# A change to a kernel

A Trainium2 kernel in raw Bass. Each change is traced through the code before it is run; then its result is given, and at the end why.

## The inputs

From the reference program:

~~~python
kernel_name = 'mk_conv_attn_hybrid_d2_conv_nchw512_r2_a7524b'
~~~

The reference program's inputs, by name, type and shape:

~~~text
x: float32 [2, 256, 32, 32]
L0_conv_norm_w: float32 [256]
L0_conv_norm_b: float32 [256]
L0_conv_wq: float32 [256, 256]
L0_conv_bq: float32 [256]
L0_conv_wk: float32 [256, 256]
L0_conv_bk: float32 [256]
L0_conv_wv: float32 [256, 256]
L0_conv_bv: float32 [256]
L0_conv_wp: float32 [256, 256]
L0_conv_bp: float32 [256]
L1_attn_Wq: float32 [256, 256]
L1_attn_bq: float32 [256]
L1_attn_Wk: float32 [256, 256]
L1_attn_bk: float32 [256]
L1_attn_Wv: float32 [256, 256]
L1_attn_bv: float32 [256]
L1_attn_Wo: float32 [256, 256]
L1_attn_bo: float32 [256]
L1_ffn_Wg: float32 [256, 8]
L1_ffn_bg: float32 [8]
L1_ffn_W1: float32 [8, 256, 384]
L1_ffn_b1: float32 [8, 384]
L1_ffn_W2: float32 [8, 384, 256]
L1_ffn_b2: float32 [8, 256]
~~~

## The kernel

This version passes the check below. Parts that the changes do not touch are left out, as marked.

~~~python
from contextlib import ExitStack
import numpy as np
import concourse.bass as bass
from concourse import mybir
ALU = mybir.AluOpType
ACT = mybir.ActivationFunctionType
AX_X = mybir.AxisListType.X
F32 = mybir.dt.float32
F16 = mybir.dt.float16
U32 = mybir.dt.uint32
U8 = mybir.dt.uint8
P = 128
B = 2
C = 256
CC = C // P
N = 1024
NT = N // P
HALF = N // 2
QUARTER = N // 4
HEADS = 8
BH = B * HEADS
# ... lines 22 to 28 left out
TT = T // P
TILES = 2 * TT + E - 1
# ... lines 31 to 39 left out
def dft_constants():
    k = np.arange(P)
    def rows(freq, length, last):
# ... lines 43 to 51 left out
    o0, io0 = rows(1 + 2 * k, HALF, False)
    o1, io1 = rows(1 + 2 * (k + P), HALF, False)
    e, ie = rows(2 + 4 * k, QUARTER, False)
    z, iz = rows(4 * k, QUARTER, True)
# ... lines 56 to 84 left out
def conv_attn_moe_kernel(nc, g, out):
    with ExitStack() as ctx:
        def sb(name, shape, dt=F32):
            return ctx.enter_context(nc.sbuf_tensor(name, shape, dt))
        def sem(name):
            return ctx.enter_context(nc.semaphore(name))
# ... lines 91 to 98 left out
        ps = ctx.enter_context(nc.psum_tensor("ps", [P, 8, 512], F32))
        psS = ps[:, 0:2, :].rearrange("p a n -> p (a n)")
        psV = ps[:, 2:6, :].rearrange("p a n -> p (a n)").rearrange("p (j c) -> p j c", c=C)
# ... lines 102 to 106 left out
        ident, blockdiag = const[:, 0:P], const[:, P:2 * P]
# ... lines 108 to 166 left out
        CROSS_PARTS = (((0, 2), (2, 4)), ((0, 2), (2, 3), (3, 4)))
# ... lines 168 to 222 left out
        def bank(f):
            return ps[:, bank_of(f), :]
# ... lines 225 to 228 left out
        filled, v_taken, a_taken, high_made = sem("filled"), sem("v_taken"), sem("a_taken"), sem("high_made")
        sums_full, sums_taken = sem("sums_full"), sem("sums_taken")
# ... lines 231 to 234 left out
        s_full, s_exp = sem("s_full"), sem("s_exp")
        x_in = [sem(f"x_in{q}") for q in range(B * CC)]
        w_in, aw_in, small_in, late_in, const_in, fwd_in = sem("w_in"), sem("aw_in"), sem("small_in"), sem("late_in"), sem("const_in"), sem("fwd_in")
        inv32_in = sem("inv32_in")
        rows_ready, mean_ready, spread_ready, affine_ready = sem("rows_ready"), sem("mean_ready"), sem("spread_ready"), sem("affine_ready")
        h32_ready, h0_high, h0_low, h1_high, h1_low = sem("h32_ready"), sem("h0_high"), sem("h0_low"), sem("h1_high"), sem("h1_low")
        bias_ready, p_high, p_low, u_ready = sem("bias_ready"), sem("p_high"), sem("p_low"), sem("u_ready")
        var_ready, rstd_ready, xf32_ready, xf_high, xf_ready = (sem(n) for n in ("var_ready", "rstd_ready", "xf32_ready", "xf_high", "xf_ready"))
        spec_ready, peak_ready, exp_ready, weight_ready = (sem(n) for n in ("spec_ready", "peak_ready", "exp_ready", "weight_ready"))
        y_ready, cx_half = [sem(f"y_ready{b}") for b in range(B)], sem("cx_half")
        shift_ready = sem("shift_ready")
        yn_ready, biased = sem("yn_ready"), sem("biased")
        even_ready = sem("even_ready")
        crossed = sem("crossed")
        v_step = sem("v_step")
        root_ready = sem("root_ready")
        out_sem = sem("out_sem")
        consts_made = sem("consts_made")
        ACTV = nc.scalar.activation
        V, PL, PE = nc.vector, nc.gpsimd, nc.tensor
# ... lines 255 to 259 left out
        before, all_ones = (const16[:, k * P:(k + 1) * P] for k in range(2))
# ... lines 261 to 280 left out
        gt = small_b[:, P:P + 4 * TT].rearrange("p (k j) -> p k j", k=4)
        cum = small_b[:, P + 4 * TT:P + 4 * TT + 4 * E].rearrange("p (k e) -> p k e", k=4)
        rt = view(work, 0, [5, TT * E], F32)
        oh = view(work, 3, [3, TT * E], F16)
        oh32 = view(work, 4, [2, TT * E], F32)
        slot = view(work, 5, [3, 2 * TT], F32)
        slot16 = view(work, 5.375, [2, 2 * TT], F16)
        slot_u = view(work, 5.5, [3, 2 * TT], F32).bitcast(U32)
        onehot_p = view(tiles, 8, [P, 2 * TT], F16)
        hot = view(tiles, 5, [TILES, 2 * TT], F16)
        onehot_t = view(tiles, 0, [TILES, 2 * TT], F16)
        pf, at_row = view(work, 6, [5, TILES], F32), view(work, 7.75, [3, TILES], F32)
        idx = sb("idx", [P, 2, TILES], U32)
        ended = view(work, 7, [TILES * E], F16)
        gx = view(late, 0, [6, C], F32)
        hf = view(late, 6, [3, HC * P], F32)
        xT = view(late, 11, [2, 2, CC * P], F16)
        ysb = view(late, 17, [4, C], F32)
        psx = [ps[:, 0, 0:CC * P], ps[:, 1, 0:CC * P]]
        psh = [ps[:, 2, 0:HC * P], ps[:, 3, 0:HC * P]]
        psy = [ps[:, 4, 0:C], ps[:, 5, 0:C]]
        ygot = [view(tiles, 0, [TT, C], F32), view(work, 0, [TT, C], F32)]
        outT = view(l0, 32, [B * CC, N], F32)
        tt = t1.rearrange("p b j c -> p (b j) c")
        wg_in, ffn_in, b1_in, b2_in = sem("wg_in"), sem("ffn_in"), sem("b1_in"), sem("b2_in")
        stage_in, we_high, we_low = [sem(f"stage_in{i}") for i in range(3)], sem("we_high"), sem("we_low")
        w2_in, row_out = sem("w2_in"), sem("row_out")
        gate_ready, gexp_ready, choice_ready, perm_part, idx_ready, where_ready = (
            sem(n) for n in ("gate_ready", "gexp_ready", "choice_ready", "perm_part", "idx_ready", "where_ready"))
        gates_ready = sem("gates_ready")
        OUT_PAIRS = ((0, 1), (2, 3), (4, 5), (6,), (7,))
        hot_weighed = sem("hot_weighed")
        gathered = [sem(f"gathered{k}") for k in range(6)]
        scattered = [sem(f"scattered{k}") for k in range(4)]
# ... lines 315 to 321 stand in the diff
            return ps[:, n, :].rearrange("p (k t) -> p k t", k=CC)
        block = ctx.enter_context(nc.Block())
        @block.sync
        def _(sp):
            for b in range(B):
                for k in range(CC):
                    sp.dma_start(x_sb[b][:, k, :], g["x"][b].rearrange("(k p) a b -> k p (a b)", p=P)[k]).then_inc(x_in[b * CC + k], 16)
                if b == 0:
                    sp.dma_start(const[:, :], g["const_f32"]).then_inc(const_in, 16)
                    for n, name in enumerate(["L0_conv_norm_w", "L0_conv_norm_b", "L0_conv_bq", "L0_conv_bk", "L0_conv_bv"]):
                        sp.dma_start(cols[:, n, :], g[name].rearrange("(k p) -> p k", p=P), allow_slow_non_contiguous=True).then_inc(small_in, 16)
            for i, name in enumerate(["fwd_hi", "fwd_lo"]):
                sp.dma_start(fwd[i][:, :], g[name]).then_inc(fwd_in, 16)
            sp.dma_start(wg_sb[:, :, :], g["L1_ffn_Wg"].rearrange("(k p) e -> p k e", p=P)).then_inc(wg_in, 16)
            sp.dma_start(inv32[:, :], g["inv_f32"]).then_inc(inv32_in, 16)
            sp.wait_ge(sums_full, B * NT)
            for e in range(E):
                sp.dma_start(b1_sb[:, E - 1 - e, :], g["L1_ffn_b1"][e].rearrange("(k p) -> p k", p=P), allow_slow_non_contiguous=True).then_inc(b1_in, 16)
            def first_load(e):
                if e >= 3:
                    sp.wait_ge(we_low, e - 2)
                sp.dma_start(stage[e % 3].rearrange("p (k h) -> p k h", k=CC),
                             g["L1_ffn_W1"][e].rearrange("(k p) h -> p k h", p=P)).then_inc(stage_in[e % 3], 16)
            def second_load(e):
                sp.dma_start(experts[:, E - 1 - e, CC * H:].rearrange("p (k h) -> p k h", k=HC),
                             g["L1_ffn_W2"][e].rearrange("(k p) h -> p k h", p=P)).then_inc(w2_in, 16)
            for e in range(3):
                first_load(e)
            for e in range(4):
                second_load(e)
            sp.wait_ge(u_ready, B * NT)
            sp.dma_start(const16, g["const_f16"]).then_inc(ffn_in, 16)
            sp.dma_start(route_f32, g["route_f32"]).then_inc(ffn_in, 16)
            for e in range(3, 8):
                first_load(e)
            for e in range(4, 8):
                second_load(e)
            sp.wait_ge(spec_ready, B)
            for e in range(E):
                sp.dma_start(b2_all[:, E - 1 - e, :], g["L1_ffn_b2"][e].partition_broadcast(P)).then_inc(b2_in, 16)
            wait_taken(sp, FIRST["I1"] + 3)
            sp.dma_start(numbers, g["numbers_f16"]).then_inc(ffn_in, 16)
            for b in range(B):
                sp.wait_ge(yn_ready, b + 1)
                sp.dma_start(xrows.rearrange("(p j) c -> p j c", p=P)[:, b * NT:(b + 1) * NT, :], yn[b][:, :, :]).then_inc(row_out, 16)
            for c in range(2):
                for k in range(4):
                    sp.wait_ge(scattered[k], 16 * len(range(k, TILES - 1 + c, 4)))
                for q in range(8):
                    sp.dma_start(ygot[c][:, 2 * q:2 * q + 2, :],
# ... lines 372 to 380 stand in the diff
        def _(pool):
            PL.memset(half_neg[:, :], -0.5).then_inc(consts_made, 1)
            PL.memset(mean_of_all[:, :], 1.0 / C).then_inc(consts_made, 1)
            pool.dma_start(bp_all[:, :], g["L0_conv_bp"].partition_broadcast(P)).then_inc(late_in, 16)
            pool.dma_start(bo_all[:, :], g["L1_attn_bo"].partition_broadcast(P)).then_inc(late_in, 16)
            pool.dma_start(bg_all[:, :], g["L1_ffn_bg"].partition_broadcast(P)).then_inc(late_in, 16)
            for n, name in enumerate(["bq", "bk", "bv"]):
                pool.dma_start(qkv_row[:, n * C:(n + 1) * C], g[f"L1_attn_{name}"].rearrange("(a n) -> a n", a=1)).then_inc(late_in, 16)
            pool.wait_ge(consts_made, 2)
            def group_root(b):
                wait_taken(pool, fills(f"gn{b}")[1])
                PL.tensor_tensor(gn[:, 3, b * CC:(b + 1) * CC], gn[:, 5, b * CC:(b + 1) * CC], half_neg[:, 0:CC], ALU.pow).then_inc(root_ready, 1)
            group_root(0)
            pool.wait_ge(h0_high, 1)
            PL.tensor_tensor(h[0][1][:, 0, :], h32[:, 0, :], h[0][0][:, 0, :], ALU.subtract).then_inc(h0_low, 1)
            def rstd(n, b, js=slice(0, NT)):
                pool.wait_ge(var_ready, n + 1)
                PL.tensor_tensor(trs[b][:, 1, js], trs[b][:, 0, js], half_neg[:, js], ALU.pow).then_inc(rstd_ready, 1)
            for n in range(B * NT):
                if n in (4, 5):
                    k = n - 4
                    pool.wait_ge(h1_high, k + 1)
                    PL.tensor_tensor(h[1][1][:, k, :], h32[:, k, :], h[1][0][:, k, :], ALU.subtract).then_inc(h1_low, 1)
                for half in range(2):
                    s = slice(half * HALF, (half + 1) * HALF)
                    pool.wait_ge(p_high, 2 * n + half + 1)
                    if n >= 2:
                        pool.wait_ge(sums_full, n - 1)
                    PL.tensor_tensor(Pt[1][:, n % 2, s], prob[:, n % 2, s], Pt[0][:, n % 2, s], ALU.subtract).then_inc(p_low, 1)
                if n == 1:
                    group_root(1)
                if n == 9:
                    rstd(0, 0)
            def cross_products(b):
                for first, last in CROSS_PARTS[b]:
                    wait_taken(pool, fills(f"Q{b}")[4 * last - 2])
                    a = slice(first, last)
# ... lines 418 to 423 left out
            rstd(3, 1, slice(0, NT // 2))
            rstd(4, 1, slice(NT // 2, NT))
            pool.wait_ge(row_out, 16 * B)
            pool.wait_ge(idx_ready, 1)
            for i in range(TILES + 7):
# ... lines 429 to 435 left out
                if s >= 0:
                    pool.wait_ge(y_taken, s + 1)
                    pool.indirect_dma_start(yrows, bass.IndirectOffsetOnAxis(idx[:, 1, s:s + 1], 0), ysb[:, s % 4, :], None).then_inc(scattered[s % 4], 16)
        @block.scalar
        def _(act):
# ... lines 441 to 446 left out
            def make_high(f, dst, src, **kw):
                act.wait_ge(filled, f + 1)
                ACTV(dst, src, ACT.Identity, **kw).then_inc(high_made, 1)
            def take(f, dst, src, **kw):
                act.wait_ge(filled, f + 1)
                ACTV(dst, src, ACT.Identity, **kw).then_inc(a_taken, 1)
# ... lines 453 to 455 left out
            def normalise(b):
# ... lines 457 to 459 left out
                for k in range(CC):
                    q = b * CC + k
                    ACTV(h32[:, k, :], x_sb[b][:, k, :], ACT.Identity, bias=gn[:, 7, q:q + 1],
                         scale=gn[:, 6, q:q + 1]).then_inc(h32_ready, 1)
# ... lines 464 to 472 left out
            def xf_hi(b):
                for i, part in enumerate((slice(0, 4), slice(4, 8))):
                    act.wait_ge(xf32_ready, 2 * b + i + 1)
                    ACTV(xf[0][:, part, :], xf32[b][:, part, :], ACT.Identity).then_inc(xf_high, 1)
# ... lines 477 to 483 left out
            def delays():
                act.wait_ge(peak_ready, 1)
                ACTV(dspace[2][0:BH, :], dspace[0][0:BH, :], ACT.Exp, bias=top[:, 16:17], scale=1.0 / (N * DK)).then_inc(exp_ready, 1)
            def first_high(e):
# ... lines 488 to 490 left out
                ACTV(first_16[:, E - 1 - e, 0:CC * H], stage[e % 3], ACT.Identity).then_inc(we_high, 1)
            def even_copies(b):
                if b:
                    act.wait_ge(y_ready[b], 2)
                for m in range(CC):
                    f = fills(f"I{b}")[m]
                    act.wait_ge(filled, f + 1)
                    ACTV(ehalf[b][:, m, 0:QUARTER], bank(f)[:, QUARTER:512], ACT.Identity).then_inc(even_ready, 1)
            def normal_rows(b):
                act.wait_ge(shift_ready, b + 1)
                for j in range(NT):
                    if b and j == NT // 2:
                        act.wait_ge(shift_ready, b + 2)
                    last = ACTV(yn[b][:, j, :], t1[:, b, j, :], ACT.Identity, bias=trs[b][:, 2, j:j + 1], scale=trs[b][:, 1, j:j + 1])
# ... lines 505 to 511 left out
            make_high(f, A[0].rearrange("p k c -> p (k c)"), bank(f), scale=ATT_SCALE)
# ... lines 513 to 516 left out
            for n in range(B * NT):
# ... lines 518 to 530 left out
                for half in range(2):
                    s = slice(half * HALF, (half + 1) * HALF)
                    ACTV(prob[:, n % 2, s], psS[:, s], ACT.Exp, bias=sm[:, 2, n:n + 1], accum_out=part[:, half, n:n + 1]).then_inc(s_exp, 1)
                if n >= 2:
                    act.wait_ge(sums_full, n - 1)
                for half in range(2):
                    s = slice(half * HALF, (half + 1) * HALF)
                    act.wait_ge(s_exp, 2 * n + half + 1)
                    ACTV(Pt[0][:, n % 2, s], prob[:, n % 2, s], ACT.Identity).then_inc(p_high, 1)
                if n == 2:
                    normalise(1)
                if n in (3, 4):
                    act.wait_ge(h32_ready, CC + n - 2)
                    ACTV(h[1][0][:, n - 3, :], h32[:, n - 3, :], ACT.Identity).then_inc(h1_high, 1)
# ... lines 545 to 555 left out
            first_high(3)
            take_qkv(1, range(5, 7))
            first_high(4)
            take_qkv(1, range(7, NT))
            turned_tokens(1)
            for e in range(5, E):
                first_high(e)
            delays()
            even_copies(0)
            even_copies(1)
            normal_rows(0)
            normal_rows(1)
            act.wait_ge(gate_ready, 1)
            ACTV(gt[:, 1, :], gt[:, 0, :], ACT.Exp).then_inc(gexp_ready, 1)
            ACTV(part[:, 0, 0:1], half_neg[:, 0:1], ACT.Gelu)
            act.wait_ge(b1_in, 16 * E)
            act.wait_ge(where_ready, 1)
            for i in range(TILES + 1):
                if i < TILES:
                    act.wait_ge(x_turned, i + 1)
                    if i >= 2:
                        act.wait_ge(hid_full, i - 1)
                    ACTV(xT[:, i % 2, 0, :], psx[i % 2], ACT.Identity).then_inc(x_high_made, 1)
                s = i - 1
                if s < 0:
                    continue
                expert = act.value_load(where[0:1, s:s + 1], min_val=0, max_val=E - 1)
                act.wait_ge(hid_full, s + 1)
                if s >= 3:
                    act.wait_ge(y_full, s - 2)
                for m in range(HC):
                    last = ACTV(hf[:, s % 3, m * P:(m + 1) * P], psh[s % 2][:, m * P:(m + 1) * P], ACT.Gelu,
# ... lines 588 to 596 stand in the diff
            def step(ins):
                steps[0] += 1
                ins.then_inc(v_step, 1)
                dve.wait_ge(v_step, steps[0])
            def full(f):
                dve.wait_ge(filled, f + 1)
            def low(f, dst, src, hi, scalar=1.0, op0=ALU.mult):
                full(f)
                dve.wait_ge(high_made, high_count(f))
                V.scalar_tensor_tensor(out=dst, in0=src, scalar=scalar, in1=hi, op0=op0, op1=ALU.subtract).then_inc(v_taken, 1)
            V.memset(ones[:, :], 1.0)
            step(V.memset(dc_row[:, :], 0.0))
            V.memset(dc_row[:, 0:1], float(N)).then_inc(rows_ready, 1)
            def channel_stats(b):
                for q in range(b * CC, (b + 1) * CC):
                    dve.wait_ge(x_in[q], 16)
                    for s in range(2):
                        last = V.bn_stats(bn[:, q, s, :], x_sb[b][:, q % CC, s * 512:(s + 1) * 512])
                    step(last)
                    last = V.bn_aggr(mv[:, q, :], bn[:, q, :, :].rearrange("p a b -> p (a b)"))
                last.then_inc(mean_ready, 1)
            def group_mean(b):
                q = slice(b * CC, (b + 1) * CC)
                f = fills(f"gn{b}")[0]
                full(f)
                V.tensor_copy(gn[:, 1, q], bank(f)[:, 0:CC]).then_inc(v_taken, 1)
                wait_taken(dve, f)
                step(V.tensor_tensor(gn[:, 2, q], mv[:, q, 0], gn[:, 1, q], ALU.subtract))
                step(V.tensor_tensor(gn[:, 4, q], gn[:, 2, q], gn[:, 2, q], ALU.mult))
                V.tensor_tensor(gn[:, 4, q], gn[:, 4, q], mv[:, q, 1], ALU.add).then_inc(spread_ready, 1)
            def group_affine(b):
                q = slice(b * CC, (b + 1) * CC)
# ... lines 629 to 671 left out
            def z_low(b, m, halves=range(2)):
                for half in halves:
                    f = FIRST[f"G{b}_{m}"] + half
                    s = slice(half * 512, (half + 1) * 512)
# ... lines 676 to 720 left out
            def token_shift(n, b, js=slice(0, NT)):
# ... lines 722 to 734 left out
            def xf_low(b):
                for i, part in enumerate((slice(0, 4), slice(4, 8))):
                    dve.wait_ge(xf_high, 2 * b + i + 1)
                    V.tensor_tensor(xf[1][:, part, :], xf32[b][:, part, :], xf[0][:, part, :], ALU.subtract).then_inc(xf_ready, 1)
            def x_low(b, m, parts=range(2)):
                for k in parts:
                    f = FIRST[f"D{b}_{m}"] + k
                    s = slice(k * 512, (k + 1) * 512)
                    low(f, xhat[1][:, m, s], bank(f), xhat[0][:, m, s])
            def cross_spectrum(b, parts):
                for part in parts:
                    first, last = CROSS_PARTS[b][part]
                    made = 2 * (len(CROSS_PARTS[0]) * b + part)
                    wait_taken(dve, fills(f"Q{b}")[4 * last - 2])
                    a, ah = slice(first, last), slice(first * HEADS, last * HEADS)
# ... lines 750 to 771 left out
            def delays():
                hs = slice(0, BH)
# ... lines 774 to 796 left out
                V.tensor_scalar(by_sum[:, :], ident[hs, hs], top[:, 18:19], None, ALU.mult).then_inc(weight_ready, 1)
# ... lines 798 to 818 left out
            def add_out_bias(b, parts=range(2)):
                for part in (slice(4 * i, 4 * i + 4) for i in parts):
                    V.tensor_tensor(t1[:, b, part, :], t1[:, b, part, :], bo_all[:, :].unsqueeze(1).to_broadcast([P, 4, C]), ALU.add).then_inc(biased, 1)
            def delay_weights():
# ... lines 823 to 826 left out
                pairs = wh_raw[:, :].rearrange("p (a i x) -> p a i x", i=2, x=BH)
                w = [wh[:, n, :].rearrange("p (a x) -> p a x", x=BH) for n in range(4)]
                V.tensor_tensor(w[2], pair_mask, pairs[:, :, 0, :], ALU.mult)
                step(V.tensor_tensor(w[0], pair_mask, pairs[:, :, 1, :], ALU.mult))
                step(V.tensor_tensor(w[1], pairs[:, :, 1, :], w[0], ALU.subtract))
                step(V.tensor_tensor(w[3], w[2], w[1], ALU.add))
            def apply_delays(b, halves=(1, 0)):
                xs = slice(b * HEADS, (b + 1) * HEADS)
# ... lines 835 to 840 left out
                for half in halves:
                    a = slice(2 * half, 2 * half + 2)
# ... lines 843 to 860 left out
            def inverse_odd(b):
                for m in range(CC):
# ... lines 863 to 865 left out
                    first = V.tensor_tensor(cx32[b][:, m, 0:HALF], ee, bank(f), ALU.add)
                    if m == 1:
                        first.then_inc(cx_half, 1)
# ... lines 869 to 897 left out
            ALL, FRONT, BACK = slice(0, NT), slice(0, NT // 2), slice(NT // 2, NT)
# ... lines 899 to 919 left out
            def route():
                chosen, count, upto, off, prods = (rt[:, k, :] for k in range(5))
                step(V.tensor_copy(chosen, gidx[:, :, :].rearrange("p j e -> p (j e)")))
                V.tensor_tensor(gt[:, 0, :], mx[:, :, 1], mx[:, :, 0], ALU.subtract).then_inc(gate_ready, 1)
# ... lines 924 to 962 left out
                step(V.scalar_tensor_tensor(out=pf[:, 0, :], in0=bank(f)[:, 0:TILES], scalar=-1.0, in1=pf[:, 1, :], op0=ALU.add, op1=ALU.add))
                V.tensor_scalar(idx[:, 0, :], pf[:, 0, :], 0.0, None, ALU.max).then_inc(idx_ready, 1)
                after = ended[0:1, :].rearrange("p (s e) -> p s e", e=E)
                step(V.tensor_tensor(after, iota_tile[0:1, :].unsqueeze(2).to_broadcast([1, TILES, E]),
                                     cum[0:1, 1, :].unsqueeze(1).to_broadcast([1, TILES, E]), ALU.is_ge))
                step(V.tensor_reduce(at_row[0:1, 0, :], after, AX_X, ALU.add))
                step(V.tensor_scalar(at_row[0:1, 1, :], at_row[0:1, 0, :], -1.0, float(E - 1), ALU.mult, ALU.add))
                step(V.tensor_scalar(at_row[0:1, 2, :], at_row[0:1, 1, :], 0.0, None, ALU.max))
                V.tensor_copy(where[:, 0:TILES], at_row[0:1, 2, :]).then_inc(where_ready, 1)
                V.tensor_scalar(pf[:, 2, :], pf[:, 1, :], 0.0, float(T), ALU.is_gt, ALU.mult)
                step(V.scalar_tensor_tensor(out=pf[:, 3, :], in0=pf[:, 0, :], scalar=0.0, in1=spare_row, op0=ALU.is_lt, op1=ALU.mult))
                step(V.tensor_tensor(pf[:, 4, :], pf[:, 0, :], pf[:, 2, :], ALU.add))
                V.tensor_tensor(idx[:, 1, :], pf[:, 4, :], pf[:, 3, :], ALU.add).then_inc(idx_ready, 1)
                dve.wait_ge(gexp_ready, 1)
                swapped, kept, own, total, share = (count[:, k * TT:(k + 1) * TT] for k in range(5))
                V.tensor_scalar(total, gt[:, 1, :], 1.0, None, ALU.add)
                step(V.tensor_tensor(swapped, by_tile(chosen)[:, :, 0], by_tile(chosen)[:, :, 1], ALU.is_gt))
                V.reciprocal(share, total)
                V.tensor_tensor(own, gt[:, 1, :], swapped, ALU.mult)
                step(V.tensor_scalar(kept, swapped, -1.0, 1.0, ALU.mult, ALU.add))
                V.tensor_tensor(own, own, kept, ALU.add)
                step(V.tensor_tensor(gt[:, 0, :], gt[:, 1, :], kept, ALU.mult))
                step(V.tensor_tensor(gt[:, 0, :], gt[:, 0, :], swapped, ALU.add))
                V.tensor_tensor(gt[:, 2, :], own, share, ALU.mult)
                V.tensor_tensor(gt[:, 3, :], gt[:, 0, :], share, ALU.mult).then_inc(gates_ready, 1)
                dve.wait_ge(gates_ready, 1)
            def take_gathered(s):
                dve.wait_ge(x_high_made, s + 1)
                V.tensor_tensor(xT[:, s % 2, 1, :], psx[s % 2], xT[:, s % 2, 0, :], ALU.subtract).then_inc(x_taken, 1)
            def take_result(s):
                e = dve.value_load(where[0:1, s:s + 1], min_val=0, max_val=E - 1)
                dve.wait_ge(y_full, s + 1)
# ... lines 995 to 1013 stand in the diff
            z_low(0, 1)
            for n in range(B * NT + 1):
                if n >= 1:
                    weigh_values(n - 1)
                if n in (6, 7):
                    z_low(1, n - 6, range(1))
                if n in (14, 15):
                    x_low(0, n - 14, range(1))
                if n < B * NT:
                    score_max(n)
                if n == 0:
                    channel_stats(1)
                if n == 1:
                    group_mean(1)
                if n == 2:
                    group_affine(1)
                if n in ATTN_STEPS:
                    attn_weight_low(ATTN_STEPS.index(n))
                if n in (6, 7):
                    z_low(1, n - 6, range(1, 2))
                if n in (14, 15):
                    x_low(0, n - 14, range(1, 2))
                if n == NT:
                    dve.wait_ge(late_in, 16 * 6)
                    take_tokens(0)
                if n == 9:
                    token_stats(0)
                if n == 10:
                    token_norm(0)
                if n in (11, 12):
                    fold_tokens(0, (n - 11,))
                if n == 11:
# ... lines 1046 to 1063 left out
            cross_spectrum(1, (0,))
            cross_spectrum(1, (1,))
            for e in range(2, 4):
                first_low(e)
            cross_spectrum(1, (2,))
            delays()
            gate_take(0, (1,))
            gate_take(1, (0,))
            w_fold()
            for e in range(6, E):
                first_low(e)
            delay_weights()
            apply_delays(0)
            gate_take(1, (1,))
            apply_delays(1, (1,))
            inverse_even(0)
            apply_delays(1, (0,))
            inverse_odd(0)
            inverse_even(1)
            inverse_odd(1)
            add_attention(0)
            spread(0, ALL)
            add_attention(1)
            spread(1, BACK)
            token_shift(3, 1, FRONT)
            gate_order(1, FRONT)
            token_shift(4, 1, BACK)
            gate_order(1, BACK)
            route()
            dve.wait_ge(b2_in, 16 * E)
            for i in range(TILES + RESULT_LAG):
                if i < TILES:
# ... lines 1096 to 1102 stand in the diff
            def fill(name):
                f = at[0]
                at[0] += 1
                assert RING[f][2] == name
                if PHASE2 + 2 <= f < PHASE2 + 4:
                    pe.wait_ge(s_exp, 2 * B * NT)
                elif PHASE2 + 4 <= f < PHASE2 + 8:
                    pe.wait_ge(sums_taken, (NT // 2) * B)
                elif before_in_bank(f) is not None:
                    wait_taken(pe, before_in_bank(f))
                return bank(f)
            def product(dst, parts, more=()):
                seq = []
                for (lh, ll), (rh, rl) in parts:
                    seq += [(lh, rh), (lh, rl), (ll, rh)]
                seq += list(more)
                for n, (lhs, rhs) in enumerate(seq):
                    last = PE.matmul(dst, lhs, rhs, start=(n == 0), stop=(n == len(seq) - 1))
                return last
            def keep_busy(dst, n):
                for _ in range(n):
                    PE.matmul(dst, qkvW[0][:, 0, 0:P], qkvW[0][:, 0, 0:512], start=True, stop=True)
            def hl(pair, *ix):
                return tuple(t[ix] for t in pair)
            S = slice(None)
            def group_means(b):
                pe.wait_ge(mean_ready, b + 1)
                PE.matmul(fill(f"gn{b}")[:, 0:CC], blockdiag, mv[:, b * CC:(b + 1) * CC, 0], start=True, stop=True).then_inc(filled, 1)
            def group_spreads(b):
                pe.wait_ge(spread_ready, b + 1)
                PE.matmul(fill(f"gn{b}")[:, 0:CC], blockdiag, gn[:, 4, b * CC:(b + 1) * CC], start=True, stop=True).then_inc(filled, 1)
            def attn_weight(w):
# ... lines 1135 to 1137 left out
                for m in range(CC):
                    for o in range(CC):
                        last = PE.transpose(dst[:, m * C + o * P:m * C + (o + 1) * P], raw(4 + w, o)[:, m * P:(m + 1) * P], ident)
# ... lines 1141 to 1145 left out
            for m in range(CC):
                for o in range(CC):
                    last = PE.transpose(dst[:, m * C + o * P:m * C + (o + 1) * P], raw(WP, o)[:, m * P:(m + 1) * P], ident)
# ... lines 1149 to 1151 left out
            for m in range(CC):
                for o in range(CC):
                    last = PE.matmul(dst[:, m * C:(m + 1) * C], raw(WQ, o)[:, m * P:(m + 1) * P], raw(WK, o), start=(o == 0), stop=(o == CC - 1))
# ... lines 1155 to 1158 left out
            for col, w, c in ((0, WK, BQ), (2, WQ, BK)):
                for m in range(CC):
                    for o in range(CC):
                        PE.matmul(dst[:, col + m:col + m + 1], raw(w, o)[:, m * P:(m + 1) * P], cols[:, c, o:o + 1], start=(o == 0), stop=(o == CC - 1))
            for o in range(CC):
                PE.matmul(dst[0:1, 4:5], cols[:, BQ, o:o + 1], cols[:, BK, o:o + 1], start=(o == 0), stop=(o == CC - 1))
            for o in range(CC):
                last = PE.matmul(dst[0:1, 8:8 + C], cols[:, BV, o:o + 1], wpT[:, o, :], start=(o == 0), stop=(o == CC - 1))
            last.then_inc(filled, 1)
            def project_queries(b, m, halves=range(2)):
# ... lines 1169 to 1171 left out
                for half in halves:
                    s = slice(half * 512, (half + 1) * 512)
                    product(fill(f"G{b}_{m}"), [(hl(A, S, k, slice(m * P, (m + 1) * P)), hl(h[b], S, k, s)) for k in range(CC)]).then_inc(filled, 1)
            def project_values(n):
# ... lines 1176 to 1179 left out
                product(fill(f"U{n}")[:, 0:C + 1], [(hl(h[b], S, k, slice(i * P, (i + 1) * P)), hl(UW, S, k, S)) for k in range(CC)],
                        [(ones[:, :], t[:, 0:C + 1]) for t in ub]).then_inc(filled, 1)
            def scores(n):
# ... lines 1183 to 1185 left out
                for half in range(2):
                    if n >= 1:
                        pe.wait_ge(s_exp, 2 * n - 1 + half)
                    product(psS[:, half * 512:(half + 1) * 512],
                            [(hl(z[b], S, k, slice(i * P, (i + 1) * P)), hl(h[b], S, k, slice(half * 512, (half + 1) * 512))) for k in range(CC)]).then_inc(s_full, 1)
            def residual(b):
# ... lines 1192 to 1195 left out
                for j in range(NT):
                    for k in range(CC):
                        PE.matmul(psV[:, j, k * P:(k + 1) * P], x_sb[b][:, k, j * P:(j + 1) * P], ident, is_transpose=True,
                                  start=(j % 2 == 0 and k == 0), stop=False, skip_group_check=True)
            def sum_values(n):
                b, i = n // NT, n % NT
                pe.wait_ge(u_ready, n + 1)
                for j in range(NT):
                    if j % (NT // 2) == 0:
                        pe.wait_ge(p_low, 2 * n + 1 + 2 * j // NT)
                    for l, r in ((0, 0), (0, 1), (1, 0)):
                        last = PE.matmul(psV[:, j, :], Pt[l][:, n % 2, j * P:(j + 1) * P], u[r][:, n % 2, :],
                                         start=False, stop=(i == NT - 1), skip_group_check=True)
# ... lines 1209 to 1212 left out
            def odd_spectrum(b, m):
                pe.wait_ge(fwd_in, 32)
                pe.wait_ge(xf_ready, 2 * b + 1)
                cs_ = slice(m * P, (m + 1) * P)
                product(fill(f"D{b}_{m}"), [(hl(xf, S, k, cs_), tuple(odd(t, k) for t in fwd)) for k in range(4)]).then_inc(filled, 1)
            def even_spectra(b, m):
                cs_ = slice(m * P, (m + 1) * P)
# ... lines 1220 to 1225 left out
            def project(b):
                pe.wait_ge(late_in, 16 * 6)
                wait_taken(pe, FIRST[f"D{b}_1"] + 1)
                for j in range(NT):
                    for lo, n in ((0, 512), (512, 256)):
                        more = [(dc_row[:, :], qkv_row[:, lo:lo + n])] if j == 6 else []
                        product(fill(f"Q{b}")[:, 0:n], [(hl(xhat, S, k, slice(j * P, (j + 1) * P)), hl(qkvW, S, k, slice(lo, lo + n))) for k in range(CC)],
                                more).then_inc(filled, 1)
            def correlate():
# ... lines 1235 to 1238 left out
                keep_busy(dst, 6)
                pe.wait_ge(spec_ready, B)
                for which in range(2):
                    for k in range(2):
                        last = PE.matmul(dst[0:BH, which * QUARTER:(which + 1) * QUARTER], sp_(4 + 2 * which + k),
# ... lines 1244 to 1246 left out
                for k in range(4):
                    last = PE.matmul(dst[0:BH, :], sp_(k), odd(inv32, k), start=(k == 0), stop=(k == 3))
                last.then_inc(filled, 1)
            def weight_spectrum():
                dst = fill("T")
                keep_busy(dst, 7)
                pe.wait_ge(weight_ready, 1)
                for j in range(NT):
                    last = PE.matmul(dst[:, j * BH:(j + 1) * BH], dspace[1][0:BH, j * P:(j + 1) * P], by_sum[:, :], start=True, stop=True)
                last.then_inc(filled, 1)
                dst = fill("W")
                keep_busy(dst, 6)
                wait_taken(pe, FIRST["T"])
                for j in range(NT):
                    if j < 4:
                        ks = [(k, tuple(odd(t, k)[:, j * P:(j + 1) * P] for t in fwd)) for k in range(4)]
                    else:
                        which = (j - 4) // 2
                        ks = [(4 + 2 * which + k, tuple(even(t, which, k)[:, (j % 2) * P:(j % 2 + 1) * P] for t in fwd)) for k in range(2)]
                    last = product(dst[:, j * BH:(j + 1) * BH],
                                   [(tab, hl(wT, S, slice(k * BH, (k + 1) * BH))) for k, tab in ks])
                last.then_inc(filled, 1)
            def inverse(b):
                for m in range(CC):
                    dst = fill(f"I{b}")
                    if m == 0:
                        keep_busy(dst, 0 if b else 10)
                    pe.wait_ge(y_ready[b], 1)
                    for which in range(2):
                        for k in range(2):
                            last = PE.matmul(dst[:, which * QUARTER:(which + 1) * QUARTER], Y32[b][:, 4 + 2 * which + k, m * P:(m + 1) * P],
                                             even(inv32, which, k), start=(k == 0), stop=(k == 1))
                    last.then_inc(filled, 1)
                for m in range(CC):
                    dst = fill(f"I{b}")
                    pe.wait_ge(y_ready[b], 2)
                    for k in range(4):
                        last = PE.matmul(dst, Y32[b][:, k, m * P:(m + 1) * P], odd(inv32, k), start=(k == 0), stop=(k == 3))
                    last.then_inc(filled, 1)
            def out_project(b):
                for j in range(NT):
# ... lines 1288 to 1293 left out
                    for k in range(CC):
                        last = PE.matmul(dst, cx32[b][:, k, j * P:(j + 1) * P], woW[:, k, :], start=(k == 0), stop=(k == CC - 1))
                    last.then_inc(filled, 1)
            def turn_tokens(b, k):
                dst = fill(f"YT{b}")
                pe.wait_ge(biased, 2 * b + k // 2 + 1)
                for m in range(CC):
                    for a in range(2):
                        last = PE.transpose(dst[:, m * 2 * P + a * P:m * 2 * P + (a + 1) * P], t1[:, b, 2 * k + a, m * P:(m + 1) * P], ident)
                last.then_inc(filled, 1)
            def gate(b, half):
# ... lines 1305 to 1307 left out
                for j in range(NT // 2):
                    at_token = (half * NT // 2 + j) * P
                    for k in range(CC):
                        last = PE.matmul(dst[:, j * E:(j + 1) * E], tT[b][:, k, at_token:at_token + P], wg_sb[:, k, :],
                                         start=(k == 0), stop=(k == CC - 1))
                last.then_inc(filled, 1)
            def gate_means():
# ... lines 1315 to 1317 left out
                for k in range(CC):
                    last = PE.matmul(dst[:, 0:E], mean_of_all[:, :], wg_sb[:, k, :], start=(k == 0), stop=(k == CC - 1))
                last.then_inc(filled, 1)
            def gate_columns():
                wait_taken(pe, FIRST["wgm"])
                dst = fill("woWg")
                for m in range(CC):
                    for o in range(CC):
                        last = PE.matmul(dst[:, m * E:(m + 1) * E], raw(7, o)[:, m * P:(m + 1) * P], wg_sb[:, o, :], start=(o == 0), stop=(o == CC - 1))
                last.then_inc(filled, 1)
            def turn_gathered(s):
# ... lines 1329 to 1331 left out
                for k in range(CC):
                    last = PE.transpose(psx[s % 2][:, k * P:(k + 1) * P], gx[:, s % 6, k * P:(k + 1) * P], ident)
# ... lines 1334 to 1348 left out
            def hidden(s):
# ... lines 1350 to 1352 left out
                for m in range(HC):
                    for n, (l, r, k) in enumerate([(l, r, k) for k in range(CC) for l, r in ((0, 0), (0, 1), (1, 0))]):
                        last = PE.matmul(psh[s % 2][:, m * P:(m + 1) * P], weight_in(s, l, k, m), xT[:, s % 2, r, k * P:(k + 1) * P],
# ... lines 1356 to 1359 left out
            def results(s):
                pe.wait_ge(gelu_done, s + 1)
                if s >= 2:
                    pe.wait_ge(y_taken, s - 1)
                for m in range(HC):
                    last = PE.matmul(psy[s % 2], hf[:, s % 3, m * P:(m + 1) * P], weight_out(s, m), start=(m == 0), stop=(m == HC - 1))
# ... lines 1366 to 1369 left out
            def read_where(i):
                n = min(8, TILES - i)
                _, at_expert[i % 16:i % 16 + n] = nc.values_load_multi_w_load_instructions(
                    where[0:1, i:i + n], engines=(mybir.EngineType.PE,), min_val=0, max_val=E - 1,
                    skip_runtime_bounds_check_because="VectorE holds them between 0 and E - 1")
            dst = fill("UW")
            for m in range(CC):
                for o in range(CC):
                    last = PE.matmul(dst[:, m * C:(m + 1) * C], raw(WV, o)[:, m * P:(m + 1) * P], wpT[:, o, :], start=(o == 0), stop=(o == CC - 1))
# ... lines 1379 to 1429 left out
            keep_busy(dst, 14)
            pe.wait_ge(choice_ready, 1)
            PE.matmul(dst[:, 0:TT * E], before, oh[:, 2, :], start=True, stop=True)
            PE.matmul(dst[:, TT * E:2 * TT * E], all_ones, oh[:, 2, :], start=True, stop=True).then_inc(filled, 1)
            dst = fill("perm")
            keep_busy(dst, 24)
            for q in range(2 * TT):
                if q == 0:
                    pe.wait_ge(hot_weighed, 1)
                if q % 8 == 0:
                    pe.wait_ge(perm_part, q // 8 + 1)
                c, j = q // TT, q % TT
                last = PE.matmul(dst[:, c * TILES:(c + 1) * TILES], onehot_p[:, :, q], onehot_t[:, :, q], start=(j == 0), stop=(j == TT - 1))
            last.then_inc(filled, 1)
            spare_bank = 6 if bank_of(FIRST["perm"]) == 7 else 7
            wait_taken(pe, max(f for f in range(len(RING)) if bank_of(f) == spare_bank))
            keep_busy(ps[:, spare_bank, :], 16)
            pe.wait_ge(idx_ready, 1)
            pe.wait_ge(where_ready, 1)
            pe.wait_ge(we_low, E)
            pe.wait_ge(w2_in, 16 * E)
            read_where(0)
            for i in range(TILES + RESULT_LAG):
                if i < TILES:
                    turn_gathered(i)
                first = hidden(i - 1) if 0 <= i - 1 < TILES else iter(())
                second = results(i - RESULT_LAG) if 0 <= i - RESULT_LAG < TILES else iter(())
                for n in range(3 * HC):
                    next(first, None)
                    next(first, None)
                    if n % 3 == 1:
                        next(second, None)
                    if n == 2 and 0 < i < TILES and i % 8 == 0:
                        read_where(i)
                    if n == 4 and i < TILES:
                        hidden_addresses(i)
                    if n == 6 and 0 <= i + 1 - RESULT_LAG < TILES:
                        result_addresses(i + 1 - RESULT_LAG)
                for _ in first:
# ... lines 1469 to 1485 stand in the diff
        'L1_ffn_W1', 'L1_ffn_b1', 'L1_ffn_W2', 'L1_ffn_b2']
def kernel(**inputs):
    import numpy as _np
    import concourse.bacc as _bacc
    from concourse import mybir as _mybir
    from concourse.bass_utils import run_bass_kernel_spmd as _run
    nc = _bacc.Bacc("TRN2", target_bir_lowering=False, num_devices=1)
    arrays, tensors = {}, {}
    given = {name: _np.ascontiguousarray(inputs[name]) for name in _INS}
    for name, a in {**given, **dft_constants()}.items():
        arrays[f"in_{name}_dram"] = a
        tensors[name] = nc.dram_tensor(f"in_{name}_dram", a.shape, _mybir.dt.from_np(a.dtype), kind="ExternalInput").ap()
    out = nc.dram_tensor("out_0_dram", (B, C, 32, 32), _mybir.dt.float32, kind="ExternalOutput").ap()
    conv_attn_moe_kernel(nc, tensors, out)
    r = _run(nc, [arrays], core_ids=[0])
    return r.results[0]["out_0_dram"]
~~~

## The check

Each version is built for the chip and then run in the instruction-level simulator with its race detector on. The run must end, and the outputs must be finite and agree with the reference within bounds. A version can fail by a data race, a semaphore race, a deadlock, NaN or inf, wrong values, a read of memory that it has not written, or a refusal by the build. The simulator fills memory that was never written with NaN and refuses most reads of bytes that still belong to an earlier tile. The race detector takes semaphore waits and drains, with what follows from them, as order. Queue order serves between TensorE's matmuls and transposes, except in the row-tile case below; on another engine it does not order a compute instruction's write after an earlier compute instruction's read, whatever the distance. It also counts as data races, when nothing orders them, two engines on one PSUM bank and 32-partition quadrant, reads included; two matmuls from different row tiles of one tiling mode into one bank and quadrant; and two Pool instructions in which different Q7 cores both read or both write the same 16 partitions, the cores being counted from each operand's start partition. A wait on an engine's compute instruction covers its earlier compute instructions. Most reads of SBUF or PSUM bytes last written under another tensor's name are refused, padding included.

## Change 1, to the kernel above

~~~diff
--- before.py
+++ after.py
@@ -315,7 +315,8 @@
         x_turned, x_high_made, x_taken, hid_full, gelu_done, y_full, y_taken = (
             sem(n) for n in ("x_turned", "x_high_made", "x_taken", "hid_full", "gelu_done", "y_full", "y_taken"))
         y_in = [[sem(f"y{c + 1}_in{q}") for q in range(8)] for c in range(2)]
-        combined, out_turned, out_taken, last_taken = sem("combined"), sem("out_turned"), sem("out_taken"), sem("last_taken")
+        weighed, out_turned = [sem(f"weighed{c}") for c in range(2)], sem("out_turned")
+        out_taken = [sem(f"out_taken_{e}") for e in ("a", "v")]
         def out_part(q):
             return outT[:, (q // 4) * CC:(q // 4 + 1) * CC, (q % 4) * 2 * P:(q % 4 + 1) * 2 * P]
         def out_bank(n):
@@ -372,9 +373,8 @@
                                  yrows[c * T:(c + 1) * T, :].rearrange("(p j) c -> p j c", p=P)[:, 2 * q:2 * q + 2, :]).then_inc(y_in[c][q], 16)
             for pairs in OUT_PAIRS:
                 b, of = pairs[0] // 4, slice(pairs[0] % 4 * 2 * P, (pairs[-1] % 4 + 1) * 2 * P)
-                sp.wait_ge(out_taken, 1 + pairs[-1])
-                if pairs[-1] == 7:
-                    sp.wait_ge(last_taken, 1)
+                sp.wait_ge(out_taken[0], pairs[-1] // 2 + 1)
+                sp.wait_ge(out_taken[1], (pairs[-1] + 1) // 2)
                 sp.dma_start(out[b].rearrange("(k p) a b -> p k (a b)", p=P)[:, :, of], outT[:, b * CC:(b + 1) * CC, of]).then_inc(out_sem, 16)
             sp.wait_ge(out_sem, 16 * len(OUT_PAIRS))
         @block.gpsimd
@@ -588,9 +588,13 @@
                                 bias=b1_sb[:, bass.ds(expert, 1), m])
                 last.then_inc(gelu_done, 1)
             for q in range(8):
+                act.wait_ge(y_in[0][q], 16)
+                for j in (2 * q, 2 * q + 1):
+                    last = ACTV(ygot[0][:, j, :], ygot[0][:, j, :], ACT.Identity, scale=gt[:, 2, j:j + 1])
+                last.then_inc(weighed[0], 1)
+            for q in (0, 2, 4, 6):
                 act.wait_ge(out_turned, q + 1)
-                ks = slice(0, 1 if q == 7 else CC)
-                ACTV(out_part(q)[:, ks, :], out_bank(q)[:, ks, :], ACT.Identity).then_inc(out_taken, 1)
+                ACTV(out_part(q), out_bank(q), ACT.Identity).then_inc(out_taken[0], 1)
         @block.vector
         def _(dve):
             steps = [0]
@@ -995,19 +999,18 @@
                 if s >= 4:
                     dve.wait_ge(scattered[s % 4], 16 * (s // 4))
                 V.tensor_tensor(ysb[:, s % 4, :], psy[s % 2], b2_all[:, bass.ds(e, 1), :].rearrange("p a c -> p (a c)"), ALU.add).then_inc(y_taken, 1)
-            def combine():
-                for c in range(2):
-                    for q in range(8):
-                        dve.wait_ge(y_in[c][q], 16)
-                        for j in (2 * q, 2 * q + 1):
-                            last = V.scalar_tensor_tensor(out=tt[:, j, :], in0=ygot[c][:, j, :], scalar=gt[:, 2 + c, j:j + 1],
-                                                          in1=tt[:, j, :], op0=ALU.mult, op1=ALU.add)
-                            if c == 1:
-                                last.then_inc(combined, 1)
-                    if c == 0:
-                        step(last)
-                dve.wait_ge(out_turned, 9)
-                V.tensor_copy(out_part(7)[:, 1, :], out_bank(0)[:, 1, :]).then_inc(last_taken, 1)
+            def weigh_second():
+                for q in range(8):
+                    dve.wait_ge(y_in[1][q], 16)
+                    for j in (2 * q, 2 * q + 1):
+                        last = V.tensor_scalar(ygot[1][:, j, :], ygot[1][:, j, :], gt[:, 3, j:j + 1], None, ALU.mult)
+                    last.then_inc(weighed[1], 1)
+                    if q in (3, 5, 7):
+                        take_out(q - 2)
+                take_out(7)
+            def take_out(q):
+                dve.wait_ge(out_turned, q + 1)
+                V.tensor_copy(out_part(q), out_bank(q)).then_inc(out_taken[1], 1)
             f = FIRST["UW"]
             low(f, UW[1][:, :, 0:C], bank(f).rearrange("p (k c) -> p k c", k=CC), UW[0][:, :, 0:C])
             z_low(0, 0)
@@ -1096,7 +1099,7 @@
                     take_gathered(i)
                 if 0 <= i - RESULT_LAG < TILES:
                     take_result(i - RESULT_LAG)
-            combine()
+            weigh_second()
         @block.tensor
         def _(pe):
             at = [0]
@@ -1469,17 +1472,26 @@
                     pass
                 for _ in second:
                     pass
+            def turn_rows(q, rows, first, end):
+                for a in range(2):
+                    for m in range(CC):
+                        last = PE.matmul(ps[:, q, m * 2 * P + a * P:m * 2 * P + (a + 1) * P], rows[:, 2 * q + a, m * P:(m + 1) * P], ident,
+                                         is_transpose=True, start=(first and a == 0 and m == 0), stop=end, skip_group_check=True)
+                return last
+            pe.wait_ge(y_taken, TILES)
+            for q in range(7):
+                turn_rows(q, tt, True, False)
+            keep_busy(ps[:, 7, :], 12)
+            for q in range(7):
+                pe.wait_ge(weighed[0], q + 1)
+                turn_rows(q, ygot[0], False, False)
+                keep_busy(ps[:, 7, :], 1)
+            turn_rows(7, tt, True, False)
+            pe.wait_ge(weighed[0], 8)
+            turn_rows(7, ygot[0], False, False)
             for q in range(8):
-                for a in range(2):
-                    pe.wait_ge(combined, 2 * q + a + 1)
-                    for m in range(CC):
-                        apart = m == 1 and q == 7
-                        if apart and a == 0:
-                            pe.wait_ge(out_taken, 1)
-                        last = PE.transpose(ps[:, 0 if apart else q, m * 2 * P + a * P:m * 2 * P + (a + 1) * P], tt[:, 2 * q + a, m * P:(m + 1) * P], ident)
-                        if a == 1 and m == 0 and q == 7:
-                            last.then_inc(out_turned, 1)
-                last.then_inc(out_turned, 1)
+                pe.wait_ge(weighed[1], q + 1)
+                turn_rows(q, ygot[1], False, True).then_inc(out_turned, 1)
 _INS = ['x', 'L0_conv_norm_w', 'L0_conv_norm_b', 'L0_conv_wq', 'L0_conv_bq', 'L0_conv_wk', 'L0_conv_bk',
         'L0_conv_wv', 'L0_conv_bv', 'L0_conv_wp', 'L0_conv_bp', 'L1_attn_Wq', 'L1_attn_bq', 'L1_attn_Wk',
         'L1_attn_bk', 'L1_attn_Wv', 'L1_attn_bv', 'L1_attn_Wo', 'L1_attn_bo', 'L1_ffn_Wg', 'L1_ffn_bg',
~~~

### Trace

1. The hunks, in order.
- Hunk 1: `combined`, `out_taken`, `last_taken` give way to `weighed[0..1]` and `out_taken[0..1]`.
- Hunk 2 (SyncE): each output DMA from `outT` waits on both `out_taken` semaphores.
- Hunk 3 (ScalarE): new in-place scaling of `ygot[0]` by `gt[:, 2, j:j + 1]`, incrementing `weighed[0]`; copies of PSUM banks 0, 2, 4, 6 into `outT`.
- Hunk 4 (VectorE): `combine()` is removed; `weigh_second()` scales `ygot[1]` by `gt[:, 3, ...]`; `take_out` copies banks 1, 3, 5, 7.
- Hunk 5: the call is renamed.
- Hunk 6 (TensorE): banks 0 to 7 accumulate the transposes of `tt`, `ygot[0]`, `ygot[1]`; `keep_busy` writes bank 7.

2. Output DMA waits. ScalarE takes q = 0, 2, 4, 6 as counts 1 to 4; VectorE takes q = 1, 3, 5, 7 as counts 1 to 4. Pair (0,1): waits 1 and 1. Pair (4,5): 3 and 3, covering q = 4 and q = 5. Pair (6,): `6 // 2 + 1` = 4 and `7 // 2` = 3. Pair (7,): 4 and 4. Each semaphore has one incrementing engine and ends at 4. Every part is copied before its DMA.

3. Cycles. VectorE at q = 3 calls `take_out(1)` and waits `out_turned` ≥ 2, which needs `weighed[1]` ≥ 2; it already stands at 4. At q = 7, `take_out(5)` needs 6 and `take_out(7)` needs 8, with `weighed[1]` at 8. TensorE needs `weighed[0]` ≥ 8 before any `out_turned`, and ScalarE issues all eight scalings before its first `out_turned` wait. The `y_in` DMAs need only `scattered`. No wait depends on itself.

4. Accumulation bits. `start=(first and a == 0 and m == 0)` is set once per bank. The Trainium skill, "PSUM — Partial Sum Buffer", states that such a matmul clears the written-bits of the whole bank, that later matmuls overwrite where the bit is clear and add where it is set, and that an fp32 transpose sets its bits. Bank 0: columns 0, 256, 128, 384 (128 wide each) are written once from `tt`, then added to twice. `ygot` is `F32`; `tt` is a view of `t1`, transposed with the same `ident` in `turn_tokens`. `keep_busy` clears only bank 7, and its last call (q = 6) precedes `turn_rows(7, tt, True, False)`, whose start clears bank 7 again. The sum is `tt + gt2·ygot0 + gt3·ygot1`, as in `combine()`.

5. Shapes and operands. `rows[:, 2 * q + a, m * P:(m + 1) * P]` is 128 × 128 in SBUF, index at most 15 of TT = 16; the output stays inside 512 columns. `V.tensor_copy` takes one PSUM input and writes SBUF. `out_bank(q)` is `p k t` with k = m, matching the column formula. All legal.

6. Early writes to banks 0 to 6. Previously bank q waited on `combined`; now only `pe.wait_ge(y_taken, TILES)` stands there. TILES = 32 + 8 − 1 = 39. Banks 4 and 5 (`psy`): `y_taken` = 39 is the last VectorE read. Banks 0 and 1 (`psx`): VectorE's `take_gathered(38)` precedes `take_result(38)` on that queue, and it waited `x_high_made` ≥ 39, covering ScalarE's read. Banks 2 and 3 (`psh`): `results(38)` waited `gelu_done` ≥ 39. Banks 6 and 7: bank 7 was cleared by `wait_taken` for `spare_bank`; bank 6 was last read in `add_attention(1)`, earlier on VectorE than `take_result(38)`. The one wait covers them all.

7. `tt` read by TensorE. `t1` is written by VectorE (`take_tokens`, `add_out_bias`, `add_attention`), all before `route()`, so `y_taken` = 39 orders it. Nothing writes `tt` afterwards, since `combine()` is gone.

8. ScalarE's new read of `gt[:, 2, :]`. The writer is `V.tensor_tensor(gt[:, 2, :], own, share, ALU.mult)`, followed by the `gates_ready` increment, which only VectorE waits on. Does ScalarE run ahead of it? `where_ready` fires before that write and does not help. ScalarE's loop, however, holds `act.wait_ge(y_full, s - 2)`; at s = 38 that is 36, and `results(35)` waited `y_taken` ≥ 34, a VectorE instruction after `route()`. A wait on an engine's compute instruction covers its earlier compute instructions, so the read is ordered. VectorE's own read of `gt[:, 3, ...]` follows `dve.wait_ge(gates_ready, 1)`.

9. ScalarE's write of `ygot[0]`, in `tiles` from offset 0. It follows `act.wait_ge(y_in[0][q], 16)`; the DMA waited on `scattered`, which followed `y_taken`, so the earlier readers of `onehot_t`, `hot`, `onehot_p` lie behind it. TensorE reads rows 2q, 2q+1 after `weighed[0]` ≥ q + 1, carried by the second ACTIVATE and covering the first. VectorE's write of `ygot[1]` in `work` follows `y_in[1][q]` in the same way, and TensorE reads after `weighed[1]` ≥ q + 1.

10. Bank sharing during evacuation. Bank q's last TensorE write increments `out_turned` to q + 1; the Trainium skill, "TensorE: Matmul & The Clock Gate", states that matmuls complete in program order. Afterwards TensorE writes only higher banks. ScalarE reads even banks, VectorE odd ones, so no bank has two engines at once. The old split of bank 7 into bank 0, with its wait on `out_taken`, has no remaining use.

11. `keep_busy` reads `qkvW[0]`. Previously the last such read came before the expert loop; now it runs after it, up to the point where `ygot[0]` is landing. The declaration of `qkvW` is left out, so an overlap with `ygot`, `gx`, `hf`, `xT` or `ysb` cannot be traced. The printed lines show `keep_busy(ps[:, spare_bank, :], 16)` reading it after routing, and the buffers written since are views of `late`, `tiles` and `work`; nothing printed places `qkvW` there. `outT` is first written after `out_turned` ≥ 1, behind every `keep_busy`.

12. Writes to `outT`, a view of `l0` at 32. ScalarE previously wrote it after `out_turned`; VectorE now writes three more parts. `out_turned` ≥ 2 follows every earlier TensorE instruction, the expert matmuls included, and through `gelu_done` and `y_taken` ScalarE's and VectorE's earlier work. The regions `(q % 4) * 2 * P` per batch are disjoint between the engines.

13. Weighing. The counts match, no cycle forms, each bank gets one start and three layers, and evacuation is split by bank. The riskiest traced access is ScalarE's read of `gt[:, 2, j:j + 1]` without a `gates_ready` wait, closed by `act.wait_ge(y_full, s - 2)` through `pe.wait_ge(y_taken, s - 1)`. The late `qkvW` read rests on an unprinted declaration and shows no fault in the printed lines. The version is expected to pass.

Verdict before the run: it passes the check (chance of passing: 80 in 100).

### Result

The version passed the check. It also gave the right result on a Trainium2 chip.

## Why change 1 passed

A near version failed with a data race:

~~~text
PsumBankConflict: PSUM bank conflict (core 0): Activation READ(ps) and the earlier DVE READ(ps) both use PSUM bank 7, partitions 0-31, and nothing orders them: the earlier instruction is DVE instruction #628 and engine Activation is only synchronized with DVE instructions through #626.
Prior Instruction I-4242 : DVE TensorCopy wait:S[out_turned]>=8 out=[dt.float32@l0_set+12032:[[12288, 128], [1, 256]]] in=[dt.float32@ps_set+3840:[[4096, 128], [1, 256]]]  update:S[out_taken_v]++1
[cut]
~~~

From that version to this one:

~~~diff
--- before.py
+++ after.py
@@ -374,5 +374,5 @@
             for pairs in OUT_PAIRS:
                 b, of = pairs[0] // 4, slice(pairs[0] % 4 * 2 * P, (pairs[-1] % 4 + 1) * 2 * P)
-                sp.wait_ge(out_taken[0], pairs[-1] // 2 + 1 + pairs[-1] // 7)
+                sp.wait_ge(out_taken[0], pairs[-1] // 2 + 1)
                 sp.wait_ge(out_taken[1], (pairs[-1] + 1) // 2)
                 sp.dma_start(out[b].rearrange("(k p) a b -> p k (a b)", p=P)[:, :, of], outT[:, b * CC:(b + 1) * CC, of]).then_inc(out_sem, 16)
@@ -593,8 +593,7 @@
                     last = ACTV(ygot[0][:, j, :], ygot[0][:, j, :], ACT.Identity, scale=gt[:, 2, j:j + 1])
                 last.then_inc(weighed[0], 1)
-            for q in (0, 2, 4, 6, 7):
+            for q in (0, 2, 4, 6):
                 act.wait_ge(out_turned, q + 1)
-                ks = slice(0, 1 if q == 7 else CC)
-                ACTV(out_part(q)[:, ks, :], out_bank(q)[:, ks, :], ACT.Identity).then_inc(out_taken[0], 1)
+                ACTV(out_part(q), out_bank(q), ACT.Identity).then_inc(out_taken[0], 1)
         @block.vector
         def _(dve):
@@ -1012,6 +1011,5 @@
             def take_out(q):
                 dve.wait_ge(out_turned, q + 1)
-                ks = slice(1 if q == 7 else 0, CC)
-                V.tensor_copy(out_part(q)[:, ks, :], out_bank(q)[:, ks, :]).then_inc(out_taken[1], 1)
+                V.tensor_copy(out_part(q), out_bank(q)).then_inc(out_taken[1], 1)
             f = FIRST["UW"]
             low(f, UW[1][:, :, 0:C], bank(f).rearrange("p (k c) -> p k c", k=CC), UW[0][:, :, 0:C])
~~~

The tightest place is the evacuation of PSUM banks 0 to 7 into `outT` by two engines whose copies do not wait on each other. It holds because each bank has one reader: ScalarE runs `for q in (0, 2, 4, 6)`, and VectorE's `take_out` serves q = 1, 3, 5, 7, copying the whole of `out_bank(q)`.

The near version split bank 7 by columns: ScalarE looped over `(0, 2, 4, 6, 7)` and took k = 0, VectorE took k = 1. Both waited only on `out_turned` ≥ 8, which orders each behind TensorE but not behind the other's copy of bank 7. The message names that pair: I-4242, the VectorE copy from `ps_set+3840` (7 × 512 + 256, the k = 1 half of bank 7), and an Activation read of bank 7.

The rule comes from the check and from the Trainium skill, "PSUM — Partial Sum Buffer": two engines on one bank and quadrant collide, read against read and disjoint columns included, with wrong data and error 1004. Message and skill agree.

The original kernel also split q = 7, but `apart` sent the k = 1 half to bank 0, and VectorE read it after `out_turned` 9, which followed `pe.wait_ge(out_taken, 1)`. The near version on a chip: not run.

The trace in hindsight. Step 10 decided it: even banks to ScalarE, odd banks to VectorE, each read after that bank's last TensorE write. No step that the verdict rests on is provably false. Step 11's list of the buffers written since is short: the printed `keep_busy` on `spare_bank` stands before `pe.wait_ge(idx_ready, 1)`, so `route()` can still write `idx`, a tensor of its own, after it. Step 11 rested on the left-out declaration of `qkvW`; the pass settles that the late `keep_busy` reads met no foreign write. Step 6 took TILES = 39 from T and E, which are not printed, and step 8 relied on the left-out increment of `y_full`. Step 7 placed `add_attention`'s write to `t1` without its printed body. Step 4's accumulation of fp32 transposes is borne out by the right values in the simulator and on the chip. Step 13 ranked the `gt[:, 2, j:j + 1]` read as riskiest; the near version's failure lay in the bank split instead.

To carry over. When PSUM evacuation is shared between ScalarE and VectorE, list the banks each engine reads and check that no bank and quadrant falls to both without a wait of one on the other, direct or through other engines; disjoint columns and a common wait on TensorE do not separate them.
